# Layer 0 to layer 1 handover: loading layer 1's first two adjacency blocks from the tail of layer 0's sync queue

A Trainium2 kernel in raw Bass, reviewed for correctness before it was run.

## The reference

~~~python
import numpy as np
import jax
import jax.numpy as jnp
def _softmax(x, axis=-1):
    return jax.nn.softmax(x, axis=axis)
def _gelu(x):
    return jax.nn.gelu(x, approximate=True)
def _silu(x):
    return jax.nn.silu(x)
def _sigmoid(x):
    return jax.nn.sigmoid(x)
def _layernorm(x, axis=-1, eps=1e-05):
    m = jnp.mean(x, axis=axis, keepdims=True)
    v = jnp.var(x, axis=axis, keepdims=True)
    return (x - m) / jnp.sqrt(v + eps)
def _scatter_add(tgt, idx, src, axis=0):
    return tgt.at[idx].add(src)
def _segment_sum(src, seg, n):
    return jax.ops.segment_sum(src, seg, n)
kernel_name = 'mk_adj_resnorm_d4_adj_r2_f758de'
def setup_inputs(seed: int=0):
    np.random.seed(seed)
    _w = jnp.asarray
    def _rec_inputs():
        import jax
        import jax.numpy as jnp
        _gk = jax.random.key(seed)
        x = -0.0002928 + 1 * jax.random.normal(jax.random.fold_in(_gk, 1), (4096, 256), jnp.float32)
        _a = jax.random.bernoulli(jax.random.fold_in(_gk, 2), 0.000976562, (4096, 4096))
        _a = jnp.logical_or(_a, jnp.swapaxes(_a, -1, -2))
        _a = jnp.logical_or(_a, jnp.eye(4096, dtype=bool))
        _af = _a.astype(jnp.float32)
        _af = _af * jax.random.uniform(jax.random.fold_in(_gk, 3), (4096, 4096), jnp.float32, 0.05, 5.41998)
        adj = _af
        return (x, adj)
    x, adj = _rec_inputs()
    def _L0_gnn_setup():
        import jax, jax.numpy as jnp
        import numpy as np
        N = 4096
        D = 256
        EPS = 1e-12
        key = jax.random.key(seed)
        k1, k2 = jax.random.split(key)
        cur = jax.random.normal(k1, (N, D), dtype=jnp.float32)
        incidence_m = jax.random.normal(k2, (N, N), dtype=jnp.float32)
        return {'cur': cur, 'incidence_m': incidence_m}
    _L0_gnn_all = _L0_gnn_setup()
    _L0_gnn_in = {k: v for k, v in _L0_gnn_all.items() if k in ()}
    del _L0_gnn_all
    def _L1_gnn_setup():
        import jax, jax.numpy as jnp
        import numpy as np
        N = 4096
        D_IN = 256
        HEADS = 8
        DPH = 256 // HEADS
        EDGE_P = 0.01
        key = jax.random.key(seed)
        k1, k2, k3 = jax.random.split(key, 3)
        H = jax.random.normal(k1, (N, D_IN), dtype=jnp.float32)
        adj = (jax.random.uniform(k2, (N, N)) < EDGE_P).astype(jnp.float32)
        limit = float(np.sqrt(6.0 / (D_IN + DPH)))
        W = jax.random.uniform(k3, (HEADS, D_IN, DPH), jnp.float32, -limit, limit)
        b = jnp.zeros((HEADS, DPH), jnp.float32)
        return {'H': H, 'adj': adj, 'W': W, 'b': b}
    _L1_gnn_all = _L1_gnn_setup()
    _L1_gnn_in = {k: v for k, v in _L1_gnn_all.items() if k in ('W', 'b')}
    del _L1_gnn_all
    def _L2_gnn_setup():
        import jax, jax.numpy as jnp
        import numpy as np
        N, F, H = (1536, 256, 4)
        D = F // H
        ALPHA = 0.5
        EPS = 1e-06
        def _batchnorm(x, gamma, beta):
            m = jnp.mean(x, axis=0)
            v = jnp.var(x, axis=0)
            return (x - m) * jax.lax.rsqrt(v + EPS) * gamma + beta
        def _masked_softmax(scores, mask):
            s = jnp.where(mask, scores, -jnp.inf)
            att = jax.nn.softmax(s, axis=-1)
            return jnp.where(mask, att, 0.0)
        def _mlp_block(x, Wm, bm, g, b):
            h = jax.nn.elu(x @ Wm.T + bm) + x
            return _batchnorm(h, g, b)
        key = jax.random.key(seed)
        ks = jax.random.split(key, 12)
        X = jax.random.normal(ks[0], (N, F), dtype=jnp.float32)
        eye = jnp.eye(N, dtype=jnp.float32)
        local = (jax.random.uniform(ks[1], (N, N)) < 32.0 / N).astype(jnp.float32)
        local = jnp.clip(local + eye, 0.0, 1.0)
        longr = (jax.random.uniform(ks[2], (N, N)) < 16.0 / N).astype(jnp.float32)
        longr = jnp.clip(longr + eye, 0.0, 1.0)
        W = jax.random.normal(ks[3], (H, D, D), dtype=jnp.float32) * 0.1
        V = jax.random.normal(ks[4], (H, 2, D, 1), dtype=jnp.float32) * 0.1
        return {'X': X, 'local_pattern': local, 'long_range_pattern': longr, 'W': W, 'V': V, 'enc_bn_gamma': jnp.ones((F,), jnp.float32), 'enc_bn_beta': jnp.zeros((F,), jnp.float32), 'enc_mlp_W': jax.random.normal(ks[5], (F, F), dtype=jnp.float32) * 0.02, 'enc_mlp_b': jnp.zeros((F,), jnp.float32), 'enc_mlp_bn_gamma': jnp.ones((F,), jnp.float32), 'enc_mlp_bn_beta': jnp.zeros((F,), jnp.float32), 'dec_mlp_W': jax.random.normal(ks[6], (F, F), dtype=jnp.float32) * 0.02, 'dec_mlp_b': jnp.zeros((F,), jnp.float32), 'dec_mlp_bn_gamma': jnp.ones((F,), jnp.float32), 'dec_mlp_bn_beta': jnp.zeros((F,), jnp.float32)}
    _L2_gnn_all = _L2_gnn_setup()
    _L2_gnn_in = {k: v for k, v in _L2_gnn_all.items() if k in ('W', 'V', 'enc_bn_gamma', 'enc_bn_beta', 'enc_mlp_W', 'enc_mlp_b', 'enc_mlp_bn_gamma', 'enc_mlp_bn_beta', 'dec_mlp_W', 'dec_mlp_b', 'dec_mlp_bn_gamma', 'dec_mlp_bn_beta')}
    del _L2_gnn_all
    def _L3_gnn_setup():
        import jax, jax.numpy as jnp
        import numpy as np
        N = 2048
        DIM_IN = 256
        DIM_Q = 256
        DIM_K = 256
        N_GRAPHS = 32
        key = jax.random.key(seed)
        ks = jax.random.split(key, 9)
        x = jax.random.normal(ks[0], (N, DIM_IN), dtype=jnp.float32)
        b = jax.random.normal(ks[1], (N, N), dtype=jnp.float32)
        edge_encoding = jax.random.normal(ks[2], (N, N), dtype=jnp.float32)
        ptr = jnp.arange(N_GRAPHS + 1, dtype=jnp.int64) * (N // N_GRAPHS)
        s_in = 1.0 / np.sqrt(DIM_IN)
        Wq = jax.random.normal(ks[3], (DIM_Q, DIM_IN), dtype=jnp.float32) * s_in
        bq = jnp.zeros((DIM_Q,), dtype=jnp.float32)
        Wk = jax.random.normal(ks[4], (DIM_K, DIM_IN), dtype=jnp.float32) * s_in
        bk = jnp.zeros((DIM_K,), dtype=jnp.float32)
        Wv = jax.random.normal(ks[5], (DIM_K, DIM_IN), dtype=jnp.float32) * s_in
        bv = jnp.zeros((DIM_K,), dtype=jnp.float32)
        return {'x': x, 'b': b, 'edge_encoding': edge_encoding, 'ptr': ptr, 'Wq': Wq, 'bq': bq, 'Wk': Wk, 'bk': bk, 'Wv': Wv, 'bv': bv}
    _L3_gnn_all = _L3_gnn_setup()
    _L3_gnn_in = {k: v for k, v in _L3_gnn_all.items() if k in ('ptr', 'Wq', 'bq', 'Wk', 'bk', 'Wv', 'bv')}
    del _L3_gnn_all
    return {'x': x, 'adj': adj, 'L1_gnn_W': _L1_gnn_in['W'], 'L1_gnn_b': _L1_gnn_in['b'], 'L2_gnn_W': _L2_gnn_in['W'], 'L2_gnn_V': _L2_gnn_in['V'], 'L2_gnn_enc_bn_gamma': _L2_gnn_in['enc_bn_gamma'], 'L2_gnn_enc_bn_beta': _L2_gnn_in['enc_bn_beta'], 'L2_gnn_enc_mlp_W': _L2_gnn_in['enc_mlp_W'], 'L2_gnn_enc_mlp_b': _L2_gnn_in['enc_mlp_b'], 'L2_gnn_enc_mlp_bn_gamma': _L2_gnn_in['enc_mlp_bn_gamma'], 'L2_gnn_enc_mlp_bn_beta': _L2_gnn_in['enc_mlp_bn_beta'], 'L2_gnn_dec_mlp_W': _L2_gnn_in['dec_mlp_W'], 'L2_gnn_dec_mlp_b': _L2_gnn_in['dec_mlp_b'], 'L2_gnn_dec_mlp_bn_gamma': _L2_gnn_in['dec_mlp_bn_gamma'], 'L2_gnn_dec_mlp_bn_beta': _L2_gnn_in['dec_mlp_bn_beta'], 'L3_gnn_ptr': _L3_gnn_in['ptr'], 'L3_gnn_Wq': _L3_gnn_in['Wq'], 'L3_gnn_bq': _L3_gnn_in['bq'], 'L3_gnn_Wk': _L3_gnn_in['Wk'], 'L3_gnn_bk': _L3_gnn_in['bk'], 'L3_gnn_Wv': _L3_gnn_in['Wv'], 'L3_gnn_bv': _L3_gnn_in['bv']}
def reference(x, adj, L1_gnn_W, L1_gnn_b, L2_gnn_W, L2_gnn_V, L2_gnn_enc_bn_gamma, L2_gnn_enc_bn_beta, L2_gnn_enc_mlp_W, L2_gnn_enc_mlp_b, L2_gnn_enc_mlp_bn_gamma, L2_gnn_enc_mlp_bn_beta, L2_gnn_dec_mlp_W, L2_gnn_dec_mlp_b, L2_gnn_dec_mlp_bn_gamma, L2_gnn_dec_mlp_bn_beta, L3_gnn_ptr, L3_gnn_Wq, L3_gnn_bq, L3_gnn_Wk, L3_gnn_bk, L3_gnn_Wv, L3_gnn_bv):
    import jax
    import jax.numpy as jnp
    def _L0_gnn_ref(cur, incidence_m):
        import jax, jax.numpy as jnp
        import numpy as np
        N = 4096
        D = 256
        EPS = 1e-12
        mask = incidence_m > 0
        head = jax.lax.stop_gradient(mask.astype(incidence_m.dtype))
        head = head / jnp.maximum(jnp.sqrt(jnp.sum(head * head, axis=-1, keepdims=True)), EPS)
        inc = incidence_m + head
        edge_fea = inc @ cur
        edge_degree = jnp.sum(inc, axis=-1, keepdims=True)
        return edge_fea / edge_degree
    def _L1_gnn_ref(H, adj, W, b):
        import jax, jax.numpy as jnp
        import numpy as np
        N = 4096
        D_IN = 256
        HEADS = 8
        DPH = 256 // HEADS
        EDGE_P = 0.01
        H_ = jnp.einsum('nd,hde->hne', H, W)
        out = jnp.einsum('nm,hme->hne', adj, H_) + b[:, None, :]
        return jnp.transpose(out, (1, 0, 2)).reshape(H.shape[0], HEADS * DPH)
    def _L2_gnn_ref(X, local_pattern, long_range_pattern, W, V, enc_bn_gamma, enc_bn_beta, enc_mlp_W, enc_mlp_b, enc_mlp_bn_gamma, enc_mlp_bn_beta, dec_mlp_W, dec_mlp_b, dec_mlp_bn_gamma, dec_mlp_bn_beta):
        import jax, jax.numpy as jnp
        import numpy as np
        N, F, H = (1536, 256, 4)
        D = F // H
        ALPHA = 0.5
        EPS = 1e-06
        def _batchnorm(x, gamma, beta):
            m = jnp.mean(x, axis=0)
            v = jnp.var(x, axis=0)
            return (x - m) * jax.lax.rsqrt(v + EPS) * gamma + beta
        def _masked_softmax(scores, mask):
            s = jnp.where(mask, scores, -jnp.inf)
            att = jax.nn.softmax(s, axis=-1)
            return jnp.where(mask, att, 0.0)
        def _mlp_block(x, Wm, bm, g, b):
            h = jax.nn.elu(x @ Wm.T + bm) + x
            return _batchnorm(h, g, b)
        n = X.shape[0]
        Xh = X.reshape(n, H, D).transpose(1, 0, 2)
        Xw = jnp.einsum('hnd,hde->hne', Xh, W)
        f1 = jnp.einsum('hnd,hd->hn', Xw, V[:, 0, :, 0])
        f2 = jnp.einsum('hnd,hd->hn', Xw, V[:, 1, :, 0])
        sig = jax.nn.sigmoid(f1[:, :, None] + f2[:, None, :])
        lmask = (local_pattern != 0)[None]
        gmask = (long_range_pattern != 0)[None]
        local_att = _masked_softmax(local_pattern[None] * sig, lmask)
        long_att = _masked_softmax(long_range_pattern[None] * sig, gmask)
        att = ALPHA * long_att + (1.0 - ALPHA) * local_att
        Xa = jnp.einsum('hij,hjd->hid', att, Xw)
        Xc = Xa.transpose(1, 0, 2).reshape(n, F)
        Xn = _batchnorm(Xc, enc_bn_gamma, enc_bn_beta)
        emb = _mlp_block(Xn, enc_mlp_W, enc_mlp_b, enc_mlp_bn_gamma, enc_mlp_bn_beta)
        Yh = emb.reshape(n, H, D).transpose(1, 0, 2)
        Y = jnp.einsum('hij,hjd->hid', att, Yh)
        Y = jnp.einsum('hnd,hed->hne', Y, W)
        Yc = Y.transpose(1, 0, 2).reshape(n, F)
        Yc = jax.nn.elu(Yc)
        out = _mlp_block(Yc, dec_mlp_W, dec_mlp_b, dec_mlp_bn_gamma, dec_mlp_bn_beta)
        return out
    def _L3_gnn_ref(x, b, edge_encoding, ptr, Wq, bq, Wk, bk, Wv, bv):
        import jax, jax.numpy as jnp
        import numpy as np
        N = 2048
        DIM_IN = 256
        DIM_Q = 256
        DIM_K = 256
        N_GRAPHS = 32
        n = x.shape[0]
        graph_id = jnp.searchsorted(ptr, jnp.arange(n), side='right') - 1
        mask = graph_id[:, None] == graph_id[None, :]
        query = x @ Wq.T + bq
        key = x @ Wk.T + bk
        value = x @ Wv.T + bv
        scale = 1.0 / jnp.sqrt(jnp.float32(query.shape[-1]))
        a = jnp.where(mask, query @ key.T * scale, 0.0)
        scores = (a + b + edge_encoding) * jnp.where(mask, 1.0, -1000000.0)
        softmax = jax.nn.softmax(scores, axis=-1) * mask
        return softmax @ value
    x = _layernorm(x + _L0_gnn_ref(x, adj), axis=-1)
    x = _layernorm(x + _L1_gnn_ref(x, adj, L1_gnn_W, L1_gnn_b), axis=-1)
    x = _layernorm(x + _L2_gnn_ref(x, adj, adj, L2_gnn_W, L2_gnn_V, L2_gnn_enc_bn_gamma, L2_gnn_enc_bn_beta, L2_gnn_enc_mlp_W, L2_gnn_enc_mlp_b, L2_gnn_enc_mlp_bn_gamma, L2_gnn_enc_mlp_bn_beta, L2_gnn_dec_mlp_W, L2_gnn_dec_mlp_b, L2_gnn_dec_mlp_bn_gamma, L2_gnn_dec_mlp_bn_beta), axis=-1)
    x = _layernorm(x + _L3_gnn_ref(x, adj, adj, L3_gnn_ptr, L3_gnn_Wq, L3_gnn_bq, L3_gnn_Wk, L3_gnn_bk, L3_gnn_Wv, L3_gnn_bv), axis=-1)
    return x
_drawn_inputs = setup_inputs
def setup_inputs(seed=0):
    import zlib
    import numpy as np
    out = dict(_drawn_inputs(seed))
    spreads = {'L1_gnn_b': (0.0, 0.8),
     'L2_gnn_enc_bn_gamma': (1.0, 0.2),
     'L2_gnn_enc_bn_beta': (0.0, 2.0),
     'L2_gnn_enc_mlp_b': (0.0, 0.8),
     'L2_gnn_enc_mlp_bn_gamma': (1.0, 0.2),
     'L2_gnn_enc_mlp_bn_beta': (0.0, 0.549),
     'L2_gnn_dec_mlp_b': (0.0, 0.8),
     'L2_gnn_dec_mlp_bn_gamma': (1.0, 0.2),
     'L2_gnn_dec_mlp_bn_beta': (0.0, 0.1),
     'L3_gnn_bq': (0.0, 0.566),
     'L3_gnn_bk': (0.0, 0.8),
     'L3_gnn_bv': (0.0, 0.1)}
    factors = {}
    for name, (base, spread) in spreads.items():
        noise = np.random.default_rng([zlib.crc32(name.encode()), seed]).standard_normal(out[name].shape)
        drawn = base * np.exp(spread * noise) if base else spread * noise
        out[name] = jnp.asarray(drawn.astype(out[name].dtype))
    for name, factor in factors.items():
        out[name] = (out[name] * factor).astype(out[name].dtype)
    return out
~~~

## The kernel before

This version passed the check below.

Parts that the change does not touch are left out, as marked.

~~~python
from contextlib import ExitStack
import concourse.bass as bass
from concourse import mybir
F32 = mybir.dt.float32
BF16 = mybir.dt.bfloat16
I32 = mybir.dt.int32
ALU = mybir.AluOpType
ACT = mybir.ActivationFunctionType
AX_X = mybir.AxisListType.X
P = 128
N = 4096
T = N // P
D = 256
KC = D // P
HEADS = 4
DH = D // HEADS
NPTR = 33
LN_EPS = 1e-5
BN_EPS = 1e-6
NORM_EPS = 1e-12
MASKED = -1.0e38
TANH_ONE = 1.0 + 2.0 ** -23
OFF_GRAPH = -1000000.0
BANK = 512
GROUP = 8
NG = T // GROUP
GW = GROUP * P
CH = N // BANK
class Steps:
    def __init__(self, eng, sem, per):
        self.eng, self.sem, self.per, self.k = eng, sem, per, per
    def tile(self, t):
        assert self.k == self.per, (self.k, self.per)
        self.base, self.k = t * self.per, 0
    def __call__(self, ins):
        self.k += 1
        ins.then_inc(self.sem, 1)
        self.eng.wait_ge(self.sem, self.base + self.k)
def early(t, n):
    return isinstance(t, int) and t < n
def late(t, n):
    return isinstance(t, int) and t >= T - n
def pairs(eng, tile):
    for q in (0,):
        tile(2 * q, 0, q)
        tile(2 * q + 1, 1, q)
    with eng.Fori(1, T // 2 - 1) as q:
        tile(2 * q, 0, q)
        tile(2 * q + 1, 1, q)
    for q in (T // 2 - 1,):
        tile(2 * q, 0, q)
        tile(2 * q + 1, 1, q)
def singles(eng, tile):
    tile(0)
    with eng.Fori(1, T - 1) as t:
        tile(t)
    tile(T - 1)
def quads(eng, tile):
    for b in range(4):
        tile(b, b, 0)
    with eng.Fori(1, T // 4 - 1) as q:
        for b in range(4):
            tile(4 * q + b, b, q)
    for b in range(4):
        tile(T - 4 + b, b, T // 4 - 1)
class Memory:
    def __init__(self, nc, ctx):
        self.nc, self.taken = nc, []
        sb = lambda name, shape, dt=F32: ctx.enter_context(nc.sbuf_tensor(name, shape, dt))
        self.arena = sb("arena", [P, 51328])
        self.ident = sb("ident", [P, P])
        self.ones_bf = sb("ones_bf", [P, P], BF16)
        self.eps = sb("eps", [P, 3])
        self.weights = sb("weights", [P, 1040])
        self.small = sb("small", [P, 384])
        self.params = sb("params", [P, 2 * 10])
        self.banks = ctx.enter_context(nc.psum_tensor("banks", [P, 8, BANK], F32))
    def at(self, start, *shape):
        n = 1
        for s in shape:
            n *= s
        v = self.arena[:, start:start + n]
        if len(shape) == 2:
            v = v.rearrange("p (a b) -> p a b", a=shape[0])
        if len(shape) == 3:
            v = v.rearrange("p (a b c) -> p a b c", a=shape[0], b=shape[1])
        return v
    def sem(self, name):
        self.taken.append(self.nc.alloc_semaphore(name))
        return self.taken[-1]
    def clear_semaphores(self):
        self.nc.clear_and_free_semaphores(self.taken)
        self.nc.all_engine_barrier()
        self.taken = []
    def sems(self, name, n):
        return [self.sem(f"{name}{i}") for i in range(n)]
def constants(nc, m, params):
    s_loaded = m.sem("c_loaded")
    s_ones = m.sem("c_ones")
    s_built = m.sem("c_built")
    with nc.Block() as block:
        @block.sync
        def _(sp):
            sp.dma_start(m.params[:], params).then_inc(s_loaded, 16)
            sp.wait_ge(s_loaded, 16)
        @block.vector
        def _(dve):
            nc.vector.memset(m.ident[:], 1.0).then_inc(s_ones, 1)
            nc.vector.memset(m.ones_bf[:], 1.0).then_inc(s_ones, 1)
            nc.vector.memset(m.eps[:, 0:1], LN_EPS).then_inc(s_ones, 1)
            nc.vector.memset(m.eps[:, 1:2], BN_EPS).then_inc(s_ones, 1)
            nc.vector.memset(m.eps[:, 2:3], -0.5).then_inc(s_ones, 1)
            dve.wait_ge(s_ones, 5)
        @block.gpsimd
        def _(pool):
            pool.wait_ge(s_ones, 1)
            nc.gpsimd.affine_select(out=m.ident[:], in_=m.ident[:], compare_op=ALU.is_equal, fill=0.0,
                                    base=0, pattern=[[-1, P]], channel_multiplier=1).then_inc(s_built, 1)
            pool.wait_ge(s_built, 1)
class Post:
    def __init__(self, m, at, bank, name):
        self.m = m
        self.pre = m.at(at, D)
        self.xn = m.at(at + 256, D)
        self.xnT = m.at(at + 512, KC, P)
        self.stats = m.at(at + 768, 6)
        self.mv = m.at(at + 776, 2)
        self.rs = m.at(at + 784, 1)
        self.spare = m.at(at + 788, 1)
        self.turned_bank = bank.rearrange("p (c n) -> p c n", c=KC)
        self.var_built = m.sem(name + "_var_built")
        self.eps_added = m.sem(name + "_eps_added")
        self.rs_built = m.sem(name + "_rs_built")
        self.normalised = m.sem(name + "_normalised")
        self.turned = m.sem(name + "_turned")
        self.copied = m.sem(name + "_turned_copied")
    def normalise(self, nc, dve, steps, t, used=None):
        steps(nc.vector.bn_stats(self.stats, self.pre))
        if not early(t, 1):
            dve.wait_ge(self.rs_built, t)
        nc.vector.memset(self.spare, 0.0)
        nc.vector.bn_aggr(self.mv, self.stats).then_inc(self.var_built, 1)
        dve.wait_ge(self.var_built, t + 1)
        dve.wait_ge(self.rs_built, t + 1)
        if used is None and not early(t, 1):
            dve.wait_ge(self.turned, t)
        nc.vector.tensor_scalar(self.xn, self.pre, self.mv[:, 0:1], self.rs, ALU.subtract,
                                ALU.mult).then_inc(self.normalised, 1)
    def deviation(self, nc, pool, t):
        pool.wait_ge(self.var_built, t + 1)
        if not early(t, 1):
            pool.wait_ge(self.normalised, t)
        nc.gpsimd.tensor_tensor(self.rs, self.mv[:, 1:2], self.m.eps[:, 0:1], ALU.add).then_inc(
            self.eps_added, 1)
        pool.wait_ge(self.eps_added, t + 1)
        nc.gpsimd.tensor_tensor(self.rs, self.rs, self.m.eps[:, 2:3], ALU.pow).then_inc(self.rs_built, 1)
    def turn(self, nc, pe, t):
        pe.wait_ge(self.normalised, t + 1)
        if not early(t, 1):
            pe.wait_ge(self.copied, t)
        for c in range(KC):
            mm = nc.tensor.transpose(self.turned_bank[:, c, :], self.xn[:, c * P:(c + 1) * P], self.m.ident[:])
        mm.then_inc(self.turned, 1)
    def copy_turned(self, nc, act, t, used):
        act.wait_ge(self.turned, t + 1)
        if not early(t, 1):
            act.wait_ge(used, t)
        nc.scalar.copy(self.xnT, self.turned_bank).then_inc(self.copied, 1)
def layer0(nc, m, x, adjT_blocks, w1):
    x_in = m.at(0, T, D + 1)
    adj_in = [m.at(24704 + 4096 * b, T, P) for b in range(2)]
    inc = [m.at(32896 + 4096 * b, T, P) for b in range(2)]
    mask = m.arena[:, 41088:43136].bitcast(BF16).rearrange("p (t i) -> p t i", t=T)
    rnorm = m.at(43136, P)
    w = m.weights[:, 0:KC * D].rearrange("p (c n) -> p c n", c=KC)
    counts = m.banks[:, 0, 0:P]
    agg = [m.banks[:, 1 + b, 0:D + 1] for b in range(2)]
    proj = m.banks[:, 4, 0:D]
    post = Post(m, 43264, m.banks[:, 3, 0:D], "l0")
    rdeg = m.at(43264 + 1024, 1)
    adj_loaded = m.sems("l0_adj_loaded", 2)
    x_loaded = m.sem("l0_x_loaded")
    w_loaded = m.sem("l0_w_loaded")
    ones_set = m.sem("l0_ones_set")
    mask_built = m.sem("l0_mask_built")
    counted = m.sem("l0_counted")
    norm_built = m.sem("l0_norm_built")
    inc_built = m.sem("l0_inc_built")
    agg_done = m.sem("l0_agg_done")
    x1_kept = m.sem("l0_x1_kept")
    proj_done = m.sem("l0_proj_done")
    proj_copied = m.sem("l0_proj_copied")
    inc_step = m.sem("l0_inc_step")
    post_step = m.sem("l0_post_step")
    with nc.Block() as block:
        @block.sync
        def _(sp):
            def tile(t, b, q):
                if not early(t, 2):
                    sp.wait_ge(inc_built, t - 1)
                sp.dma_start(adj_in[b], adjT_blocks[t].rearrange("p (j i) -> p j i", j=T)).then_inc(
                    adj_loaded[b], 16)
                if early(t, 1):
                    sp.wait_ge(adj_loaded[0], 16)
                    sp.dma_start(x_in[:, :, 0:D], x.rearrange("(t p) d -> p t d", p=P)).then_inc(x_loaded, 16)
                    sp.dma_start(w, w1.rearrange("(c p) n -> p c n", p=P)).then_inc(w_loaded, 16)
            pairs(sp, tile)
        @block.vector
        def _(dve):
            inc_steps = Steps(dve, inc_step, 3)
            post_steps = Steps(dve, post_step, 3)
            def build_mask(t, b, q):
                dve.wait_ge(adj_loaded[b], 16 * (q + 1))
                if not early(t, 1):
                    dve.wait_ge(counted, t)
                nc.vector.tensor_scalar(mask, adj_in[b], 0.0, None, ALU.is_gt).then_inc(mask_built, 1)
            def build_inc(t, b):
                inc_steps.tile(t)
                dve.wait_ge(norm_built, t + 1)
                inc_steps(nc.vector.tensor_scalar(rnorm, rnorm, NORM_EPS, None, ALU.max))
                inc_steps(nc.vector.reciprocal(rnorm, rnorm))
                if not early(t, 2):
                    dve.wait_ge(agg_done, t - 1)
                rnorm_all = rnorm.unsqueeze(1).to_broadcast([P, T, P])
                inc_steps(nc.vector.scalar_tensor_tensor(inc[b], adj_in[b], 0.0, rnorm_all,
                                                         ALU.is_gt, ALU.mult))
                nc.vector.tensor_tensor(inc[b], inc[b], adj_in[b], ALU.add).then_inc(inc_built, 1)
            def finish(t, b):
                post_steps.tile(t)
                dve.wait_ge(agg_done, t + 1)
                post_steps(nc.vector.reciprocal(rdeg, agg[b][:, D:D + 1]))
                post_steps(nc.vector.scalar_tensor_tensor(post.pre, agg[b][:, 0:D], rdeg, x_in[:, t, 0:D],
                                                          ALU.mult, ALU.add))
                if not early(t, 1):
                    dve.wait_ge(x1_kept, t)
                post.normalise(nc, dve, post_steps, t)
            nc.vector.memset(x_in[:, :, D:D + 1], 1.0).then_inc(ones_set, 1)
            dve.wait_ge(x_loaded, 16)
            build_mask(0, 0, 0)
            build_inc(0, 0)
            build_mask(1, 1, 0)
            def tile(t, b, q):
                if not early(t, 1):
                    finish(t - 1, 1 - b)
                if not late(t, 1):
                    build_inc(t + 1, 1 - b)
                if not late(t, 2):
                    build_mask(t + 2, b, q + 1)
            pairs(dve, tile)
            finish(T - 1, 1)
        @block.scalar
        def _(act):
            def norm(t):
                act.wait_ge(counted, t + 1)
                if not early(t, 1):
                    act.wait_ge(inc_built, t)
                nc.scalar.activation(rnorm, counts, ACT.Sqrt).then_inc(norm_built, 1)
            def finish(t):
                post.copy_turned(nc, act, t, proj_done)
                act.wait_ge(proj_done, t + 1)
                nc.scalar.copy(m.h[:, t, :], proj).then_inc(proj_copied, 1)
            norm(0)
            def tile(t, b, q):
                if not late(t, 1):
                    norm(t + 1)
                if not early(t, 1):
                    finish(t - 1)
            pairs(act, tile)
            finish(T - 1)
            act.wait_ge(proj_copied, T)
        @block.gpsimd
        def _(pool):
            def tile(t, b, q):
                post.deviation(nc, pool, t)
                pool.wait_ge(post.normalised, t + 1)
                nc.gpsimd.tensor_copy(m.x1[:, t, :], post.xn).then_inc(x1_kept, 1)
            pairs(pool, tile)
            pool.wait_ge(x1_kept, T)
        @block.tensor
        def _(pe):
            def count(t):
                pe.wait_ge(mask_built, t + 1)
                if not early(t, 1):
                    pe.wait_ge(norm_built, t)
                for j in range(T):
                    mm = nc.tensor.matmul(counts, m.ones_bf[:], mask[:, j, :], start=(j == 0), stop=(j == T - 1))
                mm.then_inc(counted, 1)
            def aggregate(t, b):
                pe.wait_ge(inc_built, t + 1)
                if not early(t, 2):
                    pe.wait_ge(post.normalised, t - 1)
                for j in range(T):
                    mm = nc.tensor.matmul(agg[b], inc[b][:, j, :], x_in[:, j, :],
                                          start=(j == 0), stop=(j == T - 1))
                mm.then_inc(agg_done, 1)
            def project(t):
                post.turn(nc, pe, t)
                if not early(t, 1):
                    pe.wait_ge(proj_copied, t)
                pe.wait_ge(post.copied, t + 1)
                for c in range(KC):
                    mm = nc.tensor.matmul(proj, post.xnT[:, c, :], w[:, c, :], start=(c == 0), stop=(c == KC - 1))
                mm.then_inc(proj_done, 1)
            pe.wait_ge(ones_set, 1)
            pe.wait_ge(x_loaded, 16)
            pe.wait_ge(w_loaded, 16)
            count(0)
            def tile(t, b, q):
                if not late(t, 1):
                    count(t + 1)
                aggregate(t, b)
                if not early(t, 1):
                    project(t - 1)
            pairs(pe, tile)
            project(T - 1)
def layer2_weights(nc, m, wbd, wbdT, vbd):
    wT = m.at(43264, KC, P)
    v = m.at(43520, KC, 4)
    prod = m.banks[:, 0, 0:KC * 4].rearrange("p (c k) -> p c k", c=KC)
    loaded = m.sem("lw_loaded")
    multiplied = m.sem("lw_multiplied")
    spread = m.sem("lw_spread")
    with nc.Block() as block:
        @block.sync
        def _(sp):
            sp.dma_start(m.wext[:, :, 0:P], wbd.rearrange("c p n -> p c n")).then_inc(loaded, 16)
            sp.dma_start(wT, wbdT.rearrange("c p n -> p c n")).then_inc(loaded, 16)
            sp.dma_start(v, vbd.rearrange("c p n -> p c n")).then_inc(loaded, 16)
            sp.wait_ge(loaded, 48)
        @block.tensor
        def _(pe):
            pe.wait_ge(loaded, 48)
            for c in range(KC):
                mm = nc.tensor.matmul(prod[:, c, :], wT[:, c, :], v[:, c, :], start=True, stop=True)
            mm.then_inc(multiplied, 1)
        @block.vector
        def _(dve):
            dve.wait_ge(multiplied, 1)
            dve.wait_ge(loaded, 48)
            nc.vector.tensor_copy(m.wext[:, :, P:P + 4], prod).then_inc(spread, 1)
            for h in range(HEADS):
                col = prod[:, h // 2, 2 + h % 2:3 + h % 2]
                nc.vector.tensor_copy(m.wv_rows[:, h, :], col.to_broadcast([P, P])).then_inc(spread, 1)
            nc.vector.memset(m.feats[:, :, :, DH:DH + 1], 1.0).then_inc(spread, 1)
            dve.wait_ge(spread, 2 + HEADS)
def layer1(nc, m, adjT_blocks, b1, x2_dram):
    adj_in = [m.at(24704 + 4096 * b, T, P) for b in range(2)]
    bias = m.at(50400, D)
    agg = [m.banks[:, 1 + b, 0:D] for b in range(2)]
    proj = m.banks[:, 4, 0:KC * (P + 4)].rearrange("p (c k) -> p c k", c=KC)
    f2_rows = m.banks[:, 5, :].rearrange("p (h n) -> p h n", h=HEADS)
    post = Post(m, 49280, m.banks[:, 3, 0:D], "l1")
    adj_loaded = m.sems("l1_adj_loaded", 2)
    bias_loaded = m.sem("l1_bias_loaded")
    agg_done = m.sem("l1_agg_done")
    x2_stored = m.sem("l1_x2_stored")
    proj_done = m.sem("l1_proj_done")
    proj_copied = m.sem("l1_proj_copied")
    post_step = m.sem("l1_post_step")
    with nc.Block() as block:
        @block.sync
        def _(sp):
            sp.dma_start(bias, b1.partition_broadcast(P)).then_inc(bias_loaded, 16)
            def tile(t, b, q):
                if not early(t, 2):
                    sp.wait_ge(agg_done, t - 1)
                sp.dma_start(adj_in[b], adjT_blocks[t].rearrange("p (j i) -> p j i", j=T)).then_inc(
                    adj_loaded[b], 16)
            pairs(sp, tile)
        @block.vector
        def _(dve):
            post_steps = Steps(dve, post_step, 3)
            dve.wait_ge(bias_loaded, 16)
            def tile(t, b, q):
                post_steps.tile(t)
                dve.wait_ge(agg_done, t + 1)
                if not early(t, 1):
                    dve.wait_ge(post.normalised, t)
                post_steps(nc.vector.tensor_tensor(post.pre, agg[b], bias, ALU.add))
                post_steps(nc.vector.tensor_tensor(post.pre, post.pre, m.x1[:, t, :], ALU.add))
                if not early(t, 1):
                    dve.wait_ge(x2_stored, 16 * t)
                post.normalise(nc, dve, post_steps, t)
            pairs(dve, tile)
        @block.scalar
        def _(act):
            def tile(t, b, q):
                act.wait_ge(post.normalised, t + 1)
                act.dma_start(x2_dram[t], post.xn).then_inc(x2_stored, 16)
                post.copy_turned(nc, act, t, proj_done)
                act.wait_ge(proj_done, t + 1)
                nc.scalar.copy(m.feats[:, t, :, 0:DH].rearrange("p (c k) n -> p c k n", c=KC),
                               proj[:, :, 0:P].rearrange("p c (k n) -> p c k n", k=2))
                nc.scalar.mul(m.f1[:, t, :].rearrange("p (c n) -> p c n", c=KC), proj[:, :, P:P + 2], 0.5)
                nc.scalar.copy(m.f2.rearrange("p h (t n) -> p h t n", t=T)[:, :, t, :], f2_rows).then_inc(
                    proj_copied, 1)
            pairs(act, tile)
            act.wait_ge(proj_copied, T)
            act.wait_ge(x2_stored, 16 * T)
        @block.gpsimd
        def _(pool):
            pairs(pool, lambda t, b, q: post.deviation(nc, pool, t))
        @block.tensor
        def _(pe):
            def aggregate(t, b, q):
                pe.wait_ge(adj_loaded[b], 16 * (q + 1))
                if not early(t, 2):
                    pe.wait_ge(post.normalised, t - 1)
                for j in range(T):
                    mm = nc.tensor.matmul(agg[b], adj_in[b][:, j, :], m.h[:, j, :],
                                          start=(j == 0), stop=(j == T - 1))
                mm.then_inc(agg_done, 1)
            def project(t):
                post.turn(nc, pe, t)
                if not early(t, 1):
                    pe.wait_ge(proj_copied, t)
                pe.wait_ge(post.copied, t + 1)
                for c in range(KC):
                    nc.tensor.matmul(proj[:, c, :], post.xnT[:, c, :], m.wext[:, c, :], start=True, stop=True)
                for h in range(HEADS):
                    mm = nc.tensor.matmul(f2_rows[:, h, :], m.wv_rows[:, h, :], post.xnT[:, h // 2, :],
                                          start=True, stop=True)
                mm.then_inc(proj_done, 1)
            def tile(t, b, q):
                aggregate(t, b, q)
                if not early(t, 1):
                    project(t - 1)
            pairs(pe, tile)
            project(T - 1)
def attention(nc, m, adj, out_dram, name, first):
    TC = HEADS * NG
    TANH_AHEAD, SCORE_AHEAD, EXP_AHEAD = 15, 10, 6
    e = [m.at(8320 + 4096 * h, N) for h in range(HEADS)]
    adj_in = m.at(24704, N)
    off_edge = m.at(28800, N)
    eT = [m.at(49280 + GW * i, GROUP, P) for i in range(2)]
    turned = [m.banks[:, 2 * i:2 * i + 2, :].rearrange("p a (b i) -> p (a b) i", i=P) for i in range(3)]
    slot = [n % 3 for n in range(TC - 1)] + [1]
    agg = [m.banks[:, 6 + h % 2, (DH + 1) * (h // 2):(DH + 1) * (h // 2 + 1)] for h in range(HEADS)]
    xc = m.weights[:, 0:D]
    den = m.weights[:, D:D + 1]
    top = m.weights[:, D + 2:D + 3]
    tops = m.weights[:, D + 4:D + 4 + NG]
    f1_now = [m.small[:, 2 * P + 8 * b:2 * P + 8 * b + HEADS] for b in range(2)]
    neg_top_now = [m.small[:, 2 * P + 8 * b + 4:2 * P + 8 * b + 8] for b in range(2)]
    on_vector = [] if first else [n for n in range(TC) if n % 2 == 0]
    on_scalar = [n for n in range(TC) if n not in on_vector]
    spare = m.weights[:, D + 8:D + 9]
    adj_loaded = m.sems(name + "_adj_loaded", NG)
    spare_set = m.sem(name + "_spare_set")
    off_edge_built = m.sem(name + "_off_edge_built")
    masked = m.sem(name + "_masked")
    tanh_done = m.sem(name + "_tanh_done")
    scored = m.sem(name + "_scored")
    top_found = m.sem(name + "_top_found")
    top_joined = m.sem(name + "_top_joined")
    neg_top_built = m.sem(name + "_neg_top_built")
    neg_top_kept = m.sem(name + "_neg_top_kept")
    f1_fetched = m.sem(name + "_f1_fetched")
    exp_done = m.sem(name + "_exp_done")
    turn_done = m.sem(name + "_turn_done")
    copied_by_vector = m.sem(name + "_copied_by_vector")
    copied_by_scalar = m.sem(name + "_copied_by_scalar")
    used = m.sem(name + "_used")
    agg_read = m.sem(name + "_agg_read")
    stored = m.sem(name + "_stored")
    finish_step = m.sem(name + "_finish_step")
    def ahead(t, n, k):
        return t + (n + k) // TC, (n + k) % TC
    def exists(t):
        return not (isinstance(t, int) and (t < 0 or t >= T))
    def wait_copied(eng, t, n):
        if n in on_vector:
            eng.wait_ge(copied_by_vector, len(on_vector) * t + on_vector.index(n) + 1)
        else:
            eng.wait_ge(copied_by_scalar, len(on_scalar) * t + on_scalar.index(n) + 1)
    def columns(n):
        return slice(GW * (n % NG), GW * (n % NG + 1))
    def copy_out(eng, copy, sem, t, n):
        if not exists(t):
            return
        eng.wait_ge(turn_done, TC * t + n + 1)
        if not (early(t, 1) and n < 2):
            eng.wait_ge(used, TC * t + n - 1)
        copy(eT[n % 2], turned[slot[n]]).then_inc(sem, 1)
    with nc.Block() as block:
        @block.sync
        def _(sp):
            def store(t):
                sp.wait_ge(agg_read, HEADS * (t + 1))
                sp.dma_start(out_dram[t], xc).then_inc(stored, 16)
            def tile(t, b, q):
                if not early(t, 2):
                    store(t - 2)
                for c in range(NG):
                    if not early(t, 1):
                        sp.wait_ge(scored, TC * t - NG + c + 1)
                        sp.wait_ge(adj_loaded[c], 16)
                    sp.dma_start(adj_in[:, columns(c)], adj[t][:, columns(c)]).then_inc(adj_loaded[c], 16)
            pairs(sp, tile)
            store(T - 2)
            store(T - 1)
            sp.wait_ge(stored, 16 * T)
        @block.vector
        def _(dve):
            finish_steps = Steps(dve, finish_step, 2)
            def find_off_edge(t, c):
                dve.wait_ge(adj_loaded[c], 16 * (t + 1))
                if not early(t, 1):
                    if first:
                        dve.wait_ge(top_found, TC * t - NG + c + 1)
                    else:
                        dve.wait_ge(masked, NG * (t - 1) + c + 1)
                        dve.wait_ge(scored, TC * t - NG + c + 1)
                nc.vector.tensor_scalar(off_edge[:, columns(c)], adj_in[:, columns(c)], 0.0, MASKED,
                                        ALU.is_equal, ALU.mult).then_inc(off_edge_built, 1)
            def mask(t, c):
                dve.wait_ge(off_edge_built, NG * t + c + 1)
                piece = adj_in[:, columns(c)]
                nc.vector.tensor_tensor(piece, piece, off_edge[:, columns(c)], ALU.add).then_inc(masked, 1)
            def score(t, n):
                dve.wait_ge(tanh_done, TC * t + n + 1)
                if first:
                    dve.wait_ge(adj_loaded[n % NG], 16 * (t + 1))
                else:
                    dve.wait_ge(masked, NG * t + n % NG + 1)
                c = columns(n)
                nc.vector.scalar_tensor_tensor(e[n // NG][:, c], e[n // NG][:, c], TANH_ONE, adj_in[:, c],
                                               ALU.add, ALU.mult).then_inc(scored, 1)
            def find_top(t, n):
                if n % NG == 0 and not (early(t, 1) and n == 0):
                    dve.wait_ge(top_joined, HEADS * t + n // NG)
                dve.wait_ge(off_edge_built, NG * t + n % NG + 1)
                dve.wait_ge(scored, TC * t + n + 1)
                if not (early(t, 1) and n == 0):
                    dve.wait_ge(spare_set, TC * t + n)
                nc.vector.memset(spare, 0.0).then_inc(spare_set, 1)
                chunk = e[n // NG][:, columns(n)]
                nc.vector.tensor_tensor_reduce(chunk, chunk, off_edge[:, columns(n)], 1.0, MASKED, ALU.add,
                                               ALU.max, tops[:, n % NG:n % NG + 1]).then_inc(top_found, 1)
            def join_tops(t, b, h):
                dve.wait_ge(top_found, TC * t + NG * (h + 1))
                if not (early(t, 1) and h == 0):
                    dve.wait_ge(neg_top_built, HEADS * t + h)
                nc.vector.tensor_reduce(top, tops, AX_X, ALU.max).then_inc(top_joined, 1)
                dve.wait_ge(top_joined, HEADS * t + h + 1)
                if h == 0 and not early(t, 2):
                    dve.wait_ge(exp_done, TC * (t - 1))
                    dve.wait_ge(neg_top_kept, t - 1)
                nc.vector.tensor_scalar(neg_top_now[b][:, h:h + 1], top, -0.5, -MASKED * 1e-8, ALU.mult,
                                        ALU.min).then_inc(neg_top_built, 1)
                if h == HEADS - 1:
                    dve.wait_ge(neg_top_built, HEADS * (t + 1))
                    nc.vector.tensor_copy(m.neg_top[:, t, :], neg_top_now[b]).then_inc(neg_top_kept, 1)
            def fetch_neg_top(t, b):
                if not early(t, 2):
                    dve.wait_ge(exp_done, TC * (t - 1))
                nc.vector.tensor_copy(neg_top_now[b], m.neg_top[:, t, :]).then_inc(neg_top_built, 1)
            def finish(t, h):
                finish_steps.tile(HEADS * t + h)
# ... lines 561 to 569 left out
            def find_tops(t, b, n):
                if not first:
                    if n == 0:
                        fetch_neg_top(t, b)
                    return
                if n % NG > 0:
                    find_top(t, n - 1)
# ... lines 577 to 615 left out
        def _(act):
# ... lines 617 to 620 left out
            def both(n):
                return slice(GW * (n % NG), GW * (n % NG + 2))
            def tanh(t, b, n):
                if n == 0:
# ... lines 625 to 664 left out
        def _(pe):
            def turn(t, n):
                if not exists(t):
                    return
                pe.wait_ge(exp_done, TC * t + n + 1)
                before = [k for k in range(n) if slot[k] == slot[n]]
# ... lines 671 to 695 left out
def turn_nodes(nc, m, name, src, dst, to_rows, load=None, extra=None, by_head=False):
    PER = BANK // P
    STEPS = KC * T // PER
    bank = [m.banks[:, i, :].rearrange("p (k i) -> p k i", k=PER) for i in range(8)]
    loaded = m.sems(name + "_loaded", 4)
    extra_loaded = m.sem(name + "_extra_loaded")
    turned = m.sem(name + "_turned")
    copied = m.sems(name + "_copied", 2)
    QT = T // 4
    def contents(k):
        if by_head:
            return m.banks[:, k % 8, :].rearrange("p (t h n) -> p t h n", h=HEADS, n=DH)
        return bank[k % 8]
    def blocks(k):
        if to_rows:
            t = k * PER // KC
            to = dst[:, t:t + PER // KC]
            to = to[:, :, :, 0:DH] if by_head else to.rearrange("p t (c i) -> p (t c) i", c=KC)
            return [(t + i // KC, i % KC) for i in range(PER)], to
        t, c = PER * (k // KC), k % KC
        return [(t + i, c) for i in range(PER)], dst[:, c, P * t:P * (t + PER)].rearrange(
            "p (k i) -> p k i", k=PER)
    with nc.Block() as block:
# ... lines 719 to 995 left out
def layer3(nc, m, adj, q_dram, x3_dram, kT, v_rows, g_rows, out):
# ... lines 997 to 1011 left out
    agg = [m.banks[:, 6 + b, 0:D] for b in range(2)]
    adj_loaded = m.sems("l3_adj_loaded", 4)
    q_loaded = m.sems("l3_q_loaded", 2)
    x3_loaded = m.sems("l3_x3_loaded", 2)
    plain_step = m.sem("l3_plain_step")
    qk_done = m.sem("l3_qk_done")
# ... lines 1018 to 1030 left out
    def nodes(c):
        return slice(GW * c, GW * (c + 1))
    def exists(t):
        return not (isinstance(t, int) and (t < 0 or t >= T))
    def fetch_need(eng, regs, t):
        eng.reg_load(regs, m.need[0:1, t, :])
# ... lines 1037 to 1040 left out
    with nc.Block() as block:
        @block.sync
        def _(sp):
            def load_adj(t, b, q):
                if not early(t, 4):
                    sp.wait_ge(turn_done, NG * (t - 3))
                sp.dma_start(s[b], adj[t]).then_inc(adj_loaded[b], 16)
            def load_q(t, b):
                if not early(t, 2):
# ... lines 1050 to 1068 left out
        def _(dve):
            post_steps = Steps(dve, post_step, 4)
            need = [[dve.alloc_register(f"l3_vector_need{b}_{c}") for c in range(NG)] for b in range(2)]
            def score(t, b, q, groups):
# ... lines 1073 to 1075 left out
                for c in groups:
                    piece, ids = s[b][:, nodes(c)], g_rows[:, nodes(c)]
                    def wait_for_inputs():
                        dve.wait_ge(adj_loaded[b], 16 * (q + 1))
                        if not early(t, 1):
                            dve.wait_ge(top_joined, t)
# ... lines 1082 to 1128 left out
            def finish(t, b, pair):
                post_steps.tile(t)
# ... lines 1131 to 1243 left out
PARAMS = ["enc_bn_gamma", "enc_bn_beta", "enc_mlp_b", "enc_mlp_bn_gamma", "enc_mlp_bn_beta",
          "dec_mlp_b", "dec_mlp_bn_gamma", "dec_mlp_bn_beta", "bq", "bk"]
def program(nc, x, adj, adjT_blocks, w1, b1, wbd, wbdT, vbd, params, w_enc, w_dec, wq, wk, wv, wdec_head,
            bv, ptr, out):
    def scratch(name, *shape):
        return nc.dram_tensor(name, shape, F32).ap()
# ... lines 1250 to 1253 left out
    with ExitStack() as ctx:
# ... lines 1255 to 1271 left out
        A, B, C, E = 8320, 16512, 24704, 32896
        constants(nc, m, params)
        layer0(nc, m, x, adjT_blocks, w1)
        layer2_weights(nc, m, wbd, wbdT, vbd)
        layer1(nc, m, adjT_blocks, b1, x2_dram)
        m.clear_semaphores()
        attention(nc, m, adj, xc_dram, "a1", True)
# ... lines 1279 to 1300 left out
def kernel(**inputs):
# ... lines 1302 to 1307 left out
    def block_diagonal(a):
        n = a.shape[2]
        o = np.zeros((KC, P, 2 * n), a.dtype)
        for h in range(HEADS):
            o[h // 2, DH * (h % 2):DH * (h % 2) + DH, n * (h % 2):n * (h % 2) + n] = a[h]
        return o
    v = block_diagonal(g["L2_gnn_V"][..., 0].transpose(0, 2, 1))
    params = np.stack([g["L3_gnn_" + k if k in ("bq", "bk") else "L2_gnn_" + k] for k in PARAMS])
# ... lines 1316 to 1319 left out
    arrays = {
        "x": g["x"],
        "adj": adj.reshape(T, P, N),
        "adjT_blocks": adj.reshape(T, P, T, P).transpose(0, 3, 2, 1).reshape(T, P, N),
        "w1": g["L1_gnn_W"].transpose(1, 0, 2).reshape(D, D),
        "b1": g["L1_gnn_b"].reshape(D),
# ... lines 1326 to 1340 left out
    for name, a in arrays.items():
        maps[f"in_{name}"] = np.ascontiguousarray(a)
        args.append(nc.dram_tensor(f"in_{name}", a.shape, mb.dt.from_np(a.dtype), kind="ExternalInput").ap())
    args.append(nc.dram_tensor("out_dram", (T, P, D), mb.dt.float32, kind="ExternalOutput").ap())
    program(nc, *args)
    return run(nc, [maps], core_ids=[0]).results[0]["out_dram"].reshape(N, D)
~~~

## The change

Layer 1 reads the same transposed adjacency blocks as layer 0, through the same two arena buffers. The change issues the loads of blocks 0 and 1 at the end of layer 0's sync program, as soon as the vector engine has finished with each buffer. The transfers then overlap the end of layer 0 and the short weight block between the layers. Layer 1 takes over the two load semaphores through `m.first_loaded` and starts its own loads at block 2.

~~~diff
--- before.py
+++ after.py
@@ -178,8 +178,9 @@
     proj = m.banks[:, 4, 0:D]
     post = Post(m, 43264, m.banks[:, 3, 0:D], "l0")
     rdeg = m.at(43264 + 1024, 1)
     adj_loaded = m.sems("l0_adj_loaded", 2)
+    m.first_loaded = m.sems("l1_adj_loaded", 2)
     x_loaded = m.sem("l0_x_loaded")
     w_loaded = m.sem("l0_w_loaded")
     ones_set = m.sem("l0_ones_set")
     mask_built = m.sem("l0_mask_built")
@@ -204,8 +205,12 @@
                     sp.wait_ge(adj_loaded[0], 16)
                     sp.dma_start(x_in[:, :, 0:D], x.rearrange("(t p) d -> p t d", p=P)).then_inc(x_loaded, 16)
                     sp.dma_start(w, w1.rearrange("(c p) n -> p c n", p=P)).then_inc(w_loaded, 16)
             pairs(sp, tile)
+            for b in range(2):
+                sp.wait_ge(inc_built, T - 1 + b)
+                sp.dma_start(adj_in[b], adjT_blocks[b].rearrange("p (j i) -> p j i", j=T)).then_inc(
+                    m.first_loaded[b], 16)
         @block.vector
         def _(dve):
             inc_steps = Steps(dve, inc_step, 3)
             post_steps = Steps(dve, post_step, 3)
@@ -349,9 +354,9 @@
     agg = [m.banks[:, 1 + b, 0:D] for b in range(2)]
     proj = m.banks[:, 4, 0:KC * (P + 4)].rearrange("p (c k) -> p c k", c=KC)
     f2_rows = m.banks[:, 5, :].rearrange("p (h n) -> p h n", h=HEADS)
     post = Post(m, 49280, m.banks[:, 3, 0:D], "l1")
-    adj_loaded = m.sems("l1_adj_loaded", 2)
+    adj_loaded = m.first_loaded
     bias_loaded = m.sem("l1_bias_loaded")
     agg_done = m.sem("l1_agg_done")
     x2_stored = m.sem("l1_x2_stored")
     proj_done = m.sem("l1_proj_done")
@@ -361,10 +366,11 @@
         @block.sync
         def _(sp):
             sp.dma_start(bias, b1.partition_broadcast(P)).then_inc(bias_loaded, 16)
             def tile(t, b, q):
-                if not early(t, 2):
-                    sp.wait_ge(agg_done, t - 1)
+                if early(t, 2):
+                    return
+                sp.wait_ge(agg_done, t - 1)
                 sp.dma_start(adj_in[b], adjT_blocks[t].rearrange("p (j i) -> p j i", j=T)).then_inc(
                     adj_loaded[b], 16)
             pairs(sp, tile)
         @block.vector
~~~

## The check

The check is the build for the chip, then a run in the instruction-level simulator with its race detector on. The run must end, and the outputs must be finite and agree with the reference within bounds. The ways it can end:

A. it passes
B. a data race: two accesses to the same memory (SBUF, PSUM or DRAM) that nothing orders, a PSUM bank conflict among them
C. a semaphore race: a wait that different increments can meet, or an increment or clear that is not ordered with a wait and can change what the wait sees
D. deadlock or hang: instructions wait on each other for ever, whether the build finds the cycle, the simulator stops, or the run times out
E. NaN or inf turns up in an output or on the way
F. wrong values: finite, but they differ from the reference by more than the check allows
G. a read of memory that was never written or still holds another tile's data, or an access out of bounds
H. the build refuses the kernel: no space, an operand or instruction that the hardware rules do not allow, or a check of the builder such as low-precision accumulation
I. the chip stops the program with an error

## The review, before the run

**Reuse of `adj_in` in layer 0 (largest risk).** The new DMAs overwrite arena 24704..32896, which only the vector engine reads, in `build_mask` and `build_inc`.
- Buffer 0 last holds block 30 and buffer 1 block 31. The guard is `sp.wait_ge(inc_built, T - 1 + b)`, that is 31 and 32.
- `inc_built` is raised once per `build_inc`, on its last read of `adj_in[b]`, by one engine in order. Value 31 means blocks 0..30 are built, and 32 means all are.
- The earlier `build_mask` read is ordered before it through `mask_built`, `counted`, `norm_built` and `dve.wait_ge(norm_built, t + 1)`. The `scalar_tensor_tensor` read is closed by `inc_steps`.
- The previous DMA into each buffer was awaited by the vector engine through `adj_loaded[b]`, so write after write is ordered too.

**Reachability of the waits.** `build_inc(0, 0)` plus `build_inc(t + 1, ...)` for t = 0..30 gives 32 increments. Both new waits can be met, and nothing in layer 0 waits on the new DMAs. No cycle arises.

**Memory live while the transfers cross the block boundary.** This place deserves the least trust, because the DMAs may still be in flight through layer 0's end and into `layer2_weights`.
- `layer2_weights` writes `wT` at 43264..43520 and `v` at 43520..43528, both outside 24704..32896.
- It also writes `m.wext`, `m.wv_rows` and the ones column of `m.feats`. Their definitions are not shown. The old layer 1 read `wext` and `wv_rows` while both `adj_in` buffers were cycling, and the ones column had to survive layer 1. None of them can overlap `adj_in`.
- `m.h` and `m.x1`, still being written at the end of layer 0, already coexisted with `adj_in` there.
- `inc` starts at 32896, exactly where buffer 1 ends. Layer 1's `post` (49280) and `bias` (50400) are clear of it.

**Completion seen by the consumer.** The barrier at the end of layer 0's block would not prove that these two sync DMAs have landed, but it is not relied on. PE waits directly with `pe.wait_ge(adj_loaded[b], 16 * (q + 1))`, which is 16 for t = 0 and 1. The Trainium skill's page "DMA: Bandwidth & Descriptors" says that only the full count of 16 means all the data has landed, and that is the value awaited.

**Semaphore counts in layer 1.** The prefetch gives each `first_loaded[b]` 16. Layer 1 skips t = 0 and 1 by `if early(t, 2): return`, then loads t = 2..31, or 15 more per buffer. The total is 16 * 16 = 256, matching the last PE wait at q = 15. Block 2 is issued only after `agg_done` reaches 1, which follows PE's wait for 16. Two DMAs therefore never share one of these semaphores in flight.

**Allocation and clearing.** The name `l1_adj_loaded` moves to layer 0 and is no longer allocated in layer 1, so there is no duplicate and the total held is unchanged. `clear_semaphores` runs only after layer 1. By then PE has waited for every load on both semaphores, so no increment races the clear.

**Loop tracing.** `early` is true only for Python integers, so the return takes effect only in the peeled q = 0 trips. Inside `Fori`, t is symbolic and `sp.wait_ge(agg_done, t - 1)` is emitted as before. The new code in layer 0 sits after `pairs`, with integer operands only.

**Layout and numerics.** Source, rearrangement and destination match the removed loads: block b goes to buffer b. `adjT_blocks` is an input that is only read. No arithmetic or PSUM use changes.

The remaining doubt is whether a block's end objects to an outstanding DMA. Nothing shown says so.

Chances: A 93%, B 2.5%, C 1.5%, D 1%, E 0.3%, F 0.5%, G 0.5%, H 0.6%, I 0.1%.

Forecast: A.

## The result

The version passed the check.

## Which parts matter

Each of these was run through the same check:

- the change without its part at lines 208 to 208 (from `@block.vector`) of the kernel before: deadlocked ("DeadlockException: Deadlock detected! / simulate(): machine quiescent with 47 timeline(s) still parked — deadlock: /   core 0 I-1061: parked on SemWait { wait: SyncWait { sync_type: semaphore, id: 136, ant_name: Some("l1_agg_done"), wait_mode: sem_ge_imm, wait_value: Some(1), wait_reg: None }, receive_overhead_ns: 7 }")
- the change without its part at lines 365 to 366 (from `if not early(t, 2):`) of the kernel before: failed with a data race ("RaceCondition: Single-core race (core 0) / WRITE(arena) without proper synchronization with prior op READ(arena) which is PE instruction #2179, but this WRITE is only synchronized with PE instructions through #2178. The current op is SDMA packets on HWDGE queue of SP (qSPDynamicHW) engines 0,1,2,3,4,5,6,7,8,9,10,11,12,13,14,15 (#41 on engine 0). / Prior Instruction I-1372 :  PE Matmult wait:S[l1_adj_loaded0]>=16 out=[dt.float32@banks_set+512:[[4096, 128], [1, 256]]] in=[dt.float32@arena_set+8320:[[51328, 128], [1, 256]], dt.float32@arena_set+24704:[[5132")

## Why

The version passes because the two loads that moved are guarded at both ends: against the last reader of the buffer in layer 0, and before the first reader in layer 1.

**Overwriting `adj_in` at layer 0's end.** Only the vector engine reads these buffers in layer 0. Block 30 is the last in buffer 0 and block 31 the last in buffer 1.
- The new guard `sp.wait_ge(inc_built, T - 1 + b)` asks for 31 and 32. It continues the loop's own `sp.wait_ge(inc_built, t - 1)` with t = 32 and 33.
- `inc_built` rises on the final read of a block, the `tensor_tensor` that adds `adj_in[b]`. `build_inc` runs for blocks 0 to 31, so it reaches 32.
- By code reading, T - 2 + b would let buffer 0 be overwritten before block 30 is proven used, which is a race. A value of 33 could never be reached (both not run).

**Landing before layer 1 reads.** The sync program of layer 0 ends without waiting for the two transfers. PE closes this itself with `pe.wait_ge(adj_loaded[b], 16 * (q + 1))`, which is 16 for blocks 0 and 1, on the semaphores handed over by `adj_loaded = m.first_loaded`.

The run without the loads in layer 0 fits the reading that they are the only source of the first 16 on each semaphore.
- In code order, `aggregate` on PE waits for `adj_loaded[0]` to reach 16 before its matmuls raise `agg_done`. On SP, the first two tiles return, and the wait for `agg_done` of 1 stands before the load of block 2.
- PE therefore waits for a load on SP, and SP waits for PE. The tool reports a deadlock with a wait on `l1_agg_done` for 1.
- The message names no engine. The vector engine also waits for 1 at t = 0, and its immediate value fits the reported `sem_ge_imm` better than SP's symbolic t. Either way, the missing count is the same.

**Skipping blocks 0 and 1 in layer 1.** With `if early(t, 2): return`, each semaphore gets 16 from the prefetch and 15 × 16 from layer 1, or 256. PE's last wait asks for 16 × 16 = 256.

The run that kept the old two lines loaded both blocks a second time and failed with a data race.
- The reader was a PE matmul waiting on `l1_adj_loaded0` for 16, reading arena from 24704 and writing banks from 512. Those are `adj_in[0]` at j = 0 and `agg[0]`, so it is the first matmul of block 0.
- The prefetch alone meets that wait, while the second load of block 0 has no wait on PE. The message as printed gives no address for the write, but that load fits it.
- The counts would also have run 16 ahead, so the wait for block 2 could pass before block 2 had landed. The run stopped at the earlier fault.

**Memory used while the transfers are in flight.** `layer2_weights` writes `wT` and `v` at 43264 to 43528, past 32896 where buffer 1 ends. `m.wext`, `m.wv_rows`, `m.feats`, `m.h` and `m.x1` are defined in lines left out. The old layer 1 already used or preserved them while both buffers were cycling. The race text also shows the other operand, `m.h`, at 8320.

**Semaphore lifetime.** The name moves from layer 1 to layer 0, so it is allocated once. `clear_semaphores` follows layer 1, after PE has awaited every load.

**Not settled.** No run isolates the handover of the semaphores or a shifted guard value. No timing is shown, so the gain is unmeasured.

## On a chip

The pass does not show how long the two transfers really take, nor how they share the SP queue with the weight and bias loads that follow them. The page "DMA: Bandwidth & Descriptors" of the Trainium skill says that completion is not FIFO per issuing engine; the code does not rely on that order, since the weight and bias loads raise other semaphores and PE waits for the full 16. Nothing shown reports a run on a chip.

## The review in hindsight

The forecast was right. Two steps decided it.

The first was matching the guard's values, 31 and 32, to the last blocks in each buffer and to the 32 increments of `inc_built`. The second was the count "16 * 16 = 256" together with the observation that PE waits directly for the full load.

The two runs with a part left out bear out the second step from both sides. Without the prefetch the count of 16 never arrives. With blocks 0 and 1 loaded twice, the wait for 16 no longer covers every write to the buffer. The review's statement that "Two DMAs therefore never share one of these semaphores in flight" is the property that the second run loses.

The place it trusted least, transfers outstanding across the block boundary, proved harmless in the passing run. For the tensors whose definitions are left out, its argument leaned on the earlier version having passed with the same tensors beside `adj_in`, which is sound because the change moves none of them.

## What to carry to other kernels

When a load is moved forward across a phase boundary, check both ends: the wait that frees the buffer from its last reader, and the wait of the first consumer on the load's own semaphore. Check also what the phases in between read and write while the load is in flight.

Count increments against waits over the whole loop, because the moved load must be removed from its old place exactly once. The runs show a deadlock when the early load is missing and a data race when the old load stays.
